# A change to a kernel

A Trainium2 kernel in raw Bass. Each change is traced through the code before it is run; then its result is given, and at the end why.

## The inputs

From the reference program:

~~~python
kernel_name = 'mk_seq_postln_d1_jaxref_r8_235fc1'
_drawn_inputs = setup_inputs
def setup_inputs(seed: int=0):
    np.random.seed(seed)
    _w = jnp.asarray
    def _L0_attn_setup():
        import jax, jax.numpy as jnp
        import numpy as np
        B, N, D, H = (4, 256, 128, 8)
        HD = D // H
        TEMPER = 1.0
        LN_EPS = 1e-05
        def _leaky(x):
            return jnp.where(x > 0, x, 0.01 * x)
        key = jax.random.key(seed)
        ks = jax.random.split(key, 6)
        return {'h': jax.random.normal(ks[0], (B, N, D), dtype=jnp.float32), 'Wl': jax.random.normal(ks[1], (D, D), dtype=jnp.float32) * D ** (-0.5), 'Wr': jax.random.normal(ks[2], (D, D), dtype=jnp.float32) * D ** (-0.5), 'att_l': jax.random.normal(ks[3], (1, HD), dtype=jnp.float32) * HD ** (-0.5), 'att_r': jax.random.normal(ks[4], (1, HD), dtype=jnp.float32) * HD ** (-0.5), 'Wf': jax.random.normal(ks[5], (D, D), dtype=jnp.float32) * D ** (-0.5), 'ln_gamma': jnp.ones((D,), dtype=jnp.float32), 'ln_beta': jnp.zeros((D,), dtype=jnp.float32)}
    _L0_attn_in = _L0_attn_setup()
    def _L0_ffn_setup():
        import jax, jax.numpy as jnp
        import numpy as np
        D_MODEL = 128
        D_HIDDEN = 512
        NUM_BANKS = 16
        NUM_SELECTED = 2
        key = jax.random.key(seed)
        ks = jax.random.split(key, 7)
        s = 0.02
        return {'tensor': jax.random.normal(ks[0], (4, 128, D_MODEL), dtype=jnp.float32), 'Wr': jax.random.normal(ks[1], (D_MODEL, NUM_BANKS), dtype=jnp.float32) * s, 'br': jnp.zeros((NUM_BANKS,), dtype=jnp.float32), 'W1': jax.random.normal(ks[2], (NUM_BANKS, D_MODEL, D_HIDDEN), dtype=jnp.float32) * s, 'b1': jnp.zeros((NUM_BANKS, D_HIDDEN), dtype=jnp.float32), 'W2': jax.random.normal(ks[3], (NUM_BANKS, D_HIDDEN, D_MODEL), dtype=jnp.float32) * s, 'b2': jnp.zeros((NUM_BANKS, D_MODEL), dtype=jnp.float32)}
    _L0_ffn_in = _L0_ffn_setup()
    _d = {'L0_attn_h': _L0_attn_in['h'], 'L0_attn_Wl': _L0_attn_in['Wl'], 'L0_attn_Wr': _L0_attn_in['Wr'], 'L0_attn_att_l': _L0_attn_in['att_l'], 'L0_attn_att_r': _L0_attn_in['att_r'], 'L0_attn_Wf': _L0_attn_in['Wf'], 'L0_attn_ln_gamma': _L0_attn_in['ln_gamma'], 'L0_attn_ln_beta': _L0_attn_in['ln_beta'], 'L0_ffn_Wr': _L0_ffn_in['Wr'], 'L0_ffn_br': _L0_ffn_in['br'], 'L0_ffn_W1': _L0_ffn_in['W1'], 'L0_ffn_b1': _L0_ffn_in['b1'], 'L0_ffn_W2': _L0_ffn_in['W2'], 'L0_ffn_b2': _L0_ffn_in['b2']}
    _x0 = _d['L0_attn_h']
    _d['L0_attn_h'] = jax.random.normal(jax.random.fold_in(jax.random.key(seed), 1), (8, 256, 128), dtype=_x0.dtype)
    del _x0
    return _d
def setup_inputs(seed=0):
    import zlib
    import numpy as np
    out = dict(_drawn_inputs(seed))
    spreads = {'L0_attn_ln_gamma': (1.0, 0.2),
     'L0_attn_ln_beta': (0.0, 0.1),
     'L0_ffn_br': (0.0, 0.619),
     'L0_ffn_b1': (0.0, 0.8),
     'L0_ffn_b2': (0.0, 0.625)}
    factors = {'L0_attn_Wl': 8.0,
     'L0_attn_att_l': 8.0,
     'L0_ffn_Wr': 3.81,
     'L0_ffn_W1': 7.143,
     'L0_ffn_W2': 5.526}
    for name, (base, spread) in spreads.items():
        noise = np.random.default_rng([zlib.crc32(name.encode()), seed]).standard_normal(out[name].shape)
        drawn = base * np.exp(spread * noise) if base else spread * noise
        out[name] = jnp.asarray(drawn.astype(out[name].dtype))
    for name, factor in factors.items():
        out[name] = (out[name] * factor).astype(out[name].dtype)
    return out
~~~

## The kernel

This version passes the check below. Parts that the changes do not touch are left out, as marked.

~~~python
import numpy as np
import concourse.bass as bass
from concourse import mybir
from contextlib import ExitStack
P = 128
B, N, D = 8, 256, 128
H, HD = 8, 16
E, F = 16, 512
TOK = B * N
NT = TOK // P
NLD = 4
TC = NT // NLD
# ... lines 13 to 16 left out
NHALF = 2
HB = B // NHALF
HW = HB * N
# ... lines 20 to 26 stand in the diff
REGION = TOK + P
XROWS = E * REGION
# ... lines 29 to 39 stand in the diff
        out[name] = (at, at + w)
        at += w
    return out, at
PCOLS0, PW0 = columns([("wr_t", D), ("wl_t", D), ("att_r", LANES), ("att_l", LANES), ("head_of", H), ("ident", P)])
# ... lines 44 to 50 stand in the diff
        lo, hi = CCOLS[name]
# ... lines 52 to 58 stand in the diff
    put("part", p)
    put("unfilled", P - p)
    put("eps", LN_EPS)
    put("bank_no", p)
    put("to_bank", p < e)
# ... lines 64 to 73 stand in the diff
    f32, bf16 = mybir.dt.float32, mybir.dt.bfloat16
    i32, u32 = mybir.dt.int32, mybir.dt.uint32
    ALU, ACT, AX = mybir.AluOpType, mybir.ActivationFunctionType, mybir.AxisListType.X
    ctx = ExitStack()
    with ctx:
        def sb(name, shape, dt=f32):
            return ctx.enter_context(nc.sbuf_tensor(name, shape, dt))
        def sem(name):
            return ctx.enter_context(nc.semaphore(name))
        par0, par, con = sb("par0", [P, PW0]), sb("par", [P, PW]), sb("con", [P, CWID])
        views = {}
# ... lines 85 to 87 left out
        h_sb = sb("h_sb", [P, NT, D])
        ht_sb = sb("ht_sb", [D, TOK])
# ... lines 90 to 92 left out
        b2_sb = sb("b2_sb", [P, E * D])
        ones = sb("ones", [P, P])
        ones_bf = sb("ones_bf", [P, P], bf16)
        before_bf = sb("before_bf", [P, P], bf16)
        h_beta = sb("h_beta", [P, NT, D])
        leaky = sb("leaky", [D, 2, NHALF, HW])
        leaky_r, leaky_l = leaky[:, 0, :, :], leaky[:, 1, :, :]
        neg_l = sb("neg_l", [D, NHALF, HW])
# ... lines 101 to 112 left out
        scale = sb("scale", [P, NHALF, N])
        z_sb = sb("z_sb", [P, NT, D])
        v_sb = sb("v_sb", [P, NT, D])
# ... lines 116 to 128 left out
        both = sb("both", [P, NT, E], bf16)
        exin = sb("exin", [P, NT, E + 1])
        exo = sb("exo", [P, NT, E + 1])
        esum = sb("esum", [P, NT])
        g12 = sb("g12", [P, NT * K2])
        rsel = sb("rsel", [P, TC, K2, E])
# ... lines 135 to 157 stand in the diff
        w1_now = sb("w1_now", [D, 2, F])
        hid = sb("hid", [P, 2, FC, P])
        yo = sb("yo", [P, DEPTH, D])
        first = sb("first", [P, 2])
        row_no = sb("row_no", [P, 2])
        std = sb("std", [P, NT + 1])
        last_mv = sb("last_mv", [P, NT, 2])
        last_rstd = sb("last_rstd", [P, NT])
        last_shift = sb("last_shift", [P, NT])
# ... lines 167 to 172 stand in the diff
        ps_r, ps_l, ps_sr, ps_sl, ps_small = bk[0:2], (bk[7], bk[6], bk[0], bk[1]), bk[2], bk[3], bk[4]
        ps_chunk = (bk[5], bk[6], bk[0], bk[1], bk[3])
        ps_lg, ps_rank = bk[7][:, 0:TC * E], bk[7][:, 128:128 + E * (TC + 1)]
        ps_count = bk[7][:, 128 + E * TC:128 + E * (TC + 1)]
        ps_table, ps_byq = (bk[4], bk[5]), (bk[2], bk[6])
        ps_gate = bk[7][:, 480:480 + E]
        ps_h, ps_x, ps_y = bk[0:2], bk[2], bk[3:5]
# ... lines 180 to 202 left out
        x1_ready, x1t_ready, x1t_copied, lg_ready, lg_read, both_ready, rank_ready, rank_read = (
            sem("x1_ready"), sem("x1t_ready"), sem("x1t_copied"), sem("lg_ready"), sem("lg_read"), sem("both_ready"),
            sem("rank_ready"), sem("rank_read"))
        slot_ready, pads_ready, pads_out = sem("slot_ready"), sem("pads_ready"), sem("pads_out")
        dispatched = [sem(f"dispatched{r}") for r in range(2)]
        ntl_ready, off_ready, hot_ready, hot_row_ready, rows_summed, by_q_summed, tiles_ready, by_q_ready, offs_read = (
            sem("ntl_ready"), sem("off_ready"), sem("hot_ready"), sem("hot_row_ready"), sem("rows_summed"),
# ... lines 210 to 215 stand in the diff
            sem("xt_done"), sem("xt_copied"), sem("dst_ready"), sem("first_link"), sem("row_no_link"))
        w1_ready, up_low, up_high, relu_dve, relu_act, down_done, yo_ready = (
            sem("w1_ready"), sem("up_low"), sem("up_high"), sem("relu_dve"), sem("relu_act"), sem("down_done"), sem("yo_ready"))
        ya_in = [sem(f"ya_in{j}") for j in range(NLD)]
        yb_in = [sem(f"yb_in{j}") for j in range(NLD)]
# ... lines 221 to 225 left out
        ya_v = y_rows[TOK:2 * TOK, :].rearrange("(p t) d -> p t d", t=NT)
        def tiles(j):
            return slice(TC * j, TC * (j + 1))
        def span(c):
            t0, n = CHUNKS[c]
# ... lines 231 to 250 stand in the diff
                sp.dma_start(ht_sb[:, j * CW:(j + 1) * CW], h_t[:, j * CW:(j + 1) * CW]).then_inc(ht_in[j], 16)
            def load_h(j):
                sp.dma_start(h_sb[:, tiles(j), :], h[:, tiles(j), :]).then_inc(h_in[j], 16)
            load_ht(0)
            load_ht(1)
            sp.wait_ge(ht_in[0], 16)
# ... lines 257 to 265 left out
            sp.dma_start(x_rows.rearrange("(e r) w -> r e w", r=REGION)[0:P, :, :],
                         pad_rows[:, :].unsqueeze(1).to_broadcast([P, E, W])).then_inc(pads_out, 16)
            sp.dma_start(b1_sb[:, :], b1[:, :]).then_inc(b_in, 16)
            for e in range(0, E, 4):
                sp.dma_start(w1_sb[:, e * F:(e + 4) * F], w1[:, e * F:(e + 4) * F]).then_inc(w_in, 16)
                sp.dma_start(w2_sb[:, e * F:(e + 4) * F], w2[:, e * F:(e + 4) * F]).then_inc(w_in, 16)
# ... lines 272 to 277 stand in the diff
                sp.wait_ge(dst_ready, q - DEPTH + 1)
                sp.dma_start(xg[:, k, :], x_rows[bass.ds(at, P), :]).then_inc(x_in[k], 16)
            sp.wait_ge(tiles_ready, 1)
            first_at = [address(q) for q in range(DEPTH)]
            sp.wait_ge(dispatched[0], 16 * K2 * CHUNKS[NCH - 1][0])
            for q, at in enumerate(first_at):
                sp.dma_start(xg[:, q, :], x_rows[bass.ds(at, P), :]).then_inc(x_in[q], 16)
            for q in range(DEPTH, QE):
# ... lines 286 to 296 stand in the diff
                sp.dma_start(ya[:, tiles(j), :], ya_v[:, tiles(j), :]).then_inc(ya_in[j], 16)
                sp.dma_start(yb[:, tiles(j), :], yb_v[:, tiles(j), :]).then_inc(yb_in[j], 16)
            for g, (t0, n) in enumerate(GROUPS):
                if g < NG - 1:
                    sp.wait_ge(res_act, g + 1)
# ... lines 302 to 306 left out
        def _(act):
# ... lines 308 to 310 left out
            def low(j):
                s, c = j // 2, j % 2
                act.wait_ge(fr_ready, j + 1)
                nc.scalar.activation(leaky_r[:, s, c * CW:(c + 1) * CW], ps_r[c][:, :], ACT.Copy,
                                     scale=SLOPE).then_inc(low_r_ready, 1)
# ... lines 316 to 321 left out
            def col_exp(s):
                act.wait_ge(negmax_ready, s + 1)
                nc.scalar.activation(col[:, s, :], ps_sr[:, 0:N], ACT.Exp, bias=negmax[:, s:s + 1],
                                     accum_out=tot[:, s:s + 1]).then_inc(col_ready, 1)
# ... lines 326 to 349 left out
            def norm1(c):
                t0, k, T = span(c)
                act.wait_ge(shift_ready[0], c + 1)
                for t in range(t0, t0 + k):
                    ins = nc.scalar.activation(z_sb[:, t, :], ps_chunk[c][:, (t - t0) * D:(t - t0 + 1) * D], ACT.Identity,
                                               scale=rstd[:, 0, t:t + 1], bias=shift[:, 0, t:t + 1])
# ... lines 356 to 358 left out
            def norm2(c):
                t0, k, T = span(c)
                act.wait_ge(shift_ready[1], c + 1)
                for t in range(t0, t0 + k):
                    ins = nc.scalar.activation(x1[:, t, :], v_sb[:, t, :], ACT.Identity, scale=rstd[:, 1, t:t + 1],
                                               bias=shift[:, 1, t:t + 1])
# ... lines 365 to 377 left out
            held = [act.alloc_register(f"act_bank{k}") for k in range(2)]
            def load_w1(q, k):
                act.reg_load(held[k % 2], bank[0:1, bass.ds(q, 1)])
                e = act.snap(held[k % 2], min_val=0, max_val=E - 1)
                nc.scalar.activation(w1_now[:, k % 2, :], w1_sb[:, bass.ds(e * F, F)], ACT.Copy).then_inc(w1_ready, 1)
# ... lines 383 to 407 stand in the diff
                act.wait_ge(last_mv_ready, g + 1)
                nc.scalar.activation(std[:, t0:t0 + n], last_mv[:, t0:t0 + n, 1], ACT.Sqrt,
                                     bias=views["eps"]).then_inc(std_ready, 1)
            def last_norm(g):
                t0, n = GROUPS[g]
                act.wait_ge(last_shift_ready, g + 1)
                for t in range(n):
                    ins = nc.scalar.activation(res[:, t0 + t, :], ps_acc[g][:, t * P:(t + 1) * P], ACT.Identity,
                                               scale=last_rstd[:, t0 + t:t0 + t + 1],
                                               bias=last_shift[:, t0 + t:t0 + t + 1])
# ... lines 418 to 423 left out
        def _(pool):
# ... lines 425 to 432 left out
            nc.gpsimd.tensor_copy(pad_rows[:, D:D + 1], views["part"]).then_inc(pads_ready, 1)
            nc.gpsimd.tensor_copy(before_bf[:, :], views["before"]).then_inc(before_ready, 1)
            nc.gpsimd.tensor_copy(x1_rows[:, :, D:D + 1], views["token"].unsqueeze(2)).then_inc(tags_ready, 1)
            def subtract(j):
# ... lines 437 to 473 left out
        def _(dve):
            links = [0]
            def link(ins):
                links[0] += 1
                ins.then_inc(dve_link, 1)
                dve.wait_ge(dve_link, links[0])
# ... lines 480 to 560 left out
            def logits(c):
# ... lines 562 to 564 left out
                for t in range(t0, t0 + k):
                    ins = nc.vector.scalar_tensor_tensor(lg[:, t, :], ps_lg[:, E * (t - t0):E * (t - t0 + 1)],
# ... lines 567 to 583 left out
            def rank(c):
# ... lines 585 to 587 left out
                ins = nc.vector.tensor_tensor(
# ... lines 589 to 595 left out
                nc.vector.tensor_reduce(slot[:, K2 * t0:K2 * (t0 + k)],
                                        rsel[:, 0:k, :, :].rearrange("p t k e -> p (t k) e"), AX,
                                        ALU.max).then_inc(slot_ready, 1)
                if r >= 0:
                    nc.vector.scalar_tensor_tensor(junk_e[:, r, :], ps_count[0:E, :], 1.0, views["ident"][0:E, 0:E],
# ... lines 601 to 661 stand in the diff
            scale_(0); centre_gate(0); spread_high(0); moments1(0); scores_r(1); scaling1(0); moments1(1); affine(0)
            scaling1(1); moments2(0); moments1(2); turn_col(1); scaling2(0); affine(1); scaling1(2); moments2(1)
# ... lines 664 to 669 left out
            nc.vector.tensor_tensor(exin[:, :, E:E + 1], top[:, :, 1:2], top[:, :, 0:1],
                                    ALU.subtract).then_inc(exin_ready, 1)
            def gates():
                g = g12[:, :].rearrange("p (t k) -> p t k", k=K2)
                dve.wait_ge(exo_ready, 1)
# ... lines 675 to 701 stand in the diff
                nc.vector.scalar_tensor_tensor(row_no[:, 0:n], first[:, 0:n], float(TOK), tags[:, k:k + n, 0],
                                               ALU.mult, ALU.add).then_inc(row_no_link, n)
            def index(q, k, n=2):
                dve.wait_ge(row_no_link, q + n)
                nc.vector.tensor_tensor(dst[:, bass.ds(q, n)], row_no[:, 0:n], past[:, bass.ds(q, n)],
                                        ALU.add).then_inc(dst_ready, n)
# ... lines 708 to 712 left out
            relu_low(0, 0, 1)
            copy_xt(1, 1)
# ... lines 715 to 721 stand in the diff
                    copy_xt(q + 2, k + 2)
                more = not known(q) or q + 1 < Q
                n = 2 if not known(q) or q + 2 < Q else 1
                if k % 2:
                    index_first(q + 1, (k + 1) % DEPTH, n)
                if more:
                    relu_low(q + 1, k + 1, 0)
                if k % 2:
                    index_row(q + 1, (k + 1) % DEPTH, n)
                if more:
                    relu_low(q + 1, k + 1, 1)
                if k % 2:
                    index(q + 1, (k + 1) % DEPTH, n)
                add_b2(q, k, i)
            loop(dve, step)
            def last_moments(g):
                t0, n = GROUPS[g]
                dve.wait_ge(acc_done, g + 1)
                for t in range(n):
                    ins = nc.vector.bn_stats(last_bst[:, t0 + t, :], ps_acc[g][:, t * P:(t + 1) * P])
                link(ins)
# ... lines 743 to 763 left out
        def _(pe):
            ident = views["ident"]
# ... lines 766 to 897 left out
            def offsets(r):
                pe.wait_ge(ntl_ready, r + 1)
# ... lines 900 to 906 stand in the diff
                lo, hi = TABLE_COLS[r]
                n = hi - lo
                pe.wait_ge(hot_row_ready, r + 1)
                for u in range(1 + r):
                    nc.tensor.matmul(ps_table[r][:, 64 + u * n:64 + (u + 1) * n], ones[0:E, :], hot_row[:, u, lo:hi],
# ... lines 912 to 914 left out
            def tables(r):
                lo, hi = TABLE_COLS[r]
# ... lines 917 to 932 left out
            scores_r(1); mix(1); left(3); mix(2); turn_col(1); turn(0); scores_l(1); logits(0); turn(1); pool_h(1)
            rank(0); turn(2); apart(1); logits(1); carry_h(3); cross(1); rank(1); mix(3); logits(2); carry_h(4)
# ... lines 935 to 948 stand in the diff
                        if c == 0:
# ... lines 950 to 968 stand in the diff
            for _ in range(IDLE):
                nc.tensor.matmul(ps_x[:, 0:P], ident, ident, start=True, stop=True)
# ... lines 971 to 982 stand in the diff
                if g == 3:
                    pe.wait_ge(relu_dve, 2 * Q)
                    pe.wait_ge(relu_act, Q)
                nc.tensor.matmul(ps_acc[g][:, 0:n * P].rearrange("p (t d) -> p t d", t=n), ident, x1[:, t0:t0 + n, :],
# ... lines 987 to 998 left out
def kernel(L0_attn_h, L0_attn_Wl, L0_attn_Wr, L0_attn_att_l, L0_attn_att_r, L0_attn_Wf, L0_attn_ln_gamma,
# ... lines 1000 to 1005 left out
    h, wl, wr, att_l, att_r, wf, gamma, beta, gw, gb, w1, b1, w2, b2 = a
    def rows(v):
# ... lines 1008 to 1015 left out
    ins = {
        "h": h.reshape(NHALF, HB, 2, P, D).transpose(3, 0, 2, 1, 4).reshape(P, NT, D),
        "h_t": h.reshape(TOK, D).T,
        "first_params": np.concatenate([wr.T, wl.T, head_lanes(att_r), head_lanes(att_l), head_of, np.eye(P, dtype=np.float32)],
                                       axis=1),
        "params": np.concatenate([wf.T, rows(gamma), rows(beta), gw, rows(gb)], axis=1),
# ... lines 1022 to 1027 left out
    ins = {k: np.ascontiguousarray(v) for k, v in ins.items()}
# ... lines 1029 to 1031 left out
    x_rows = nc.dram_tensor("x_rows", (XROWS, W), mybir.dt.float32, kind="Internal").ap()
# ... lines 1033 to 1037 left out
~~~

## The check

Each version is built for the chip and then run in the instruction-level simulator with its race detector on. The run must end, and the outputs must be finite and agree with the reference within bounds. A version can fail by a data race, a semaphore race, a deadlock, NaN or inf, wrong values, a read of memory that it has not written, or a refusal by the build. The simulator fills memory that was never written with NaN and refuses most reads of bytes that still belong to an earlier tile. The race detector takes semaphore waits and drains, with what follows from them, as order. Queue order serves between TensorE's matmuls and transposes, except in the row-tile case below; on another engine it does not order a compute instruction's write after an earlier compute instruction's read, whatever the distance. It also counts as data races, when nothing orders them, two engines on one PSUM bank and 32-partition quadrant, reads included; two matmuls from different row tiles of one tiling mode into one bank and quadrant; and two Pool instructions in which different Q7 cores both read or both write the same 16 partitions, the cores being counted from each operand's start partition. A wait on an engine's compute instruction covers its earlier compute instructions. Most reads of SBUF or PSUM bytes last written under another tensor's name are refused, padding included.

## Change 1, to the kernel above

~~~diff
--- before.py
+++ after.py
@@ -20,7 +20,10 @@
 LANES = 32
 FC = F // P
 K2 = 2
-Q = (TOK * K2 + E * (P - 1)) // P
+S = P // 2
+FULL = TOK * K2 // P
+Q = FULL + E // 2
+QC = FULL + E
 QE = 8
 LN_EPS = 1e-5
 SLOPE = 0.01
@@ -29,11 +32,10 @@
 W = D + 2
 DEPTH = 4
 YROWS = K2 * TOK
-DIAG_FROM = 12
 IDLE = 9
 GROUPS = ((0, 4), (4, 4), (8, 4), (12, 2), (14, 2))
 NG = len(GROUPS)
-TABLE_COLS = ((0, QE), (QE, Q))
+TABLE_COLS = ((0, QE), (QE, QC))
 def columns(widths):
     at, out = 0, {}
     for name, w in widths:
@@ -44,7 +46,8 @@
 PCOLS, PW = columns([("wf_t", D), ("gamma", D), ("beta", D), ("gate_w", E), ("gate_b", E)])
 CCOLS, CWID = columns([("before", P), ("token", NT), ("iota_e", E), ("part", 1), ("unfilled", 1), ("eps", 1),
                        ("bank_no", P), ("to_bank", E), ("upto_bank", E), ("full_floor", E), ("tile_floor", E),
-                       ("tile", Q), ("tile_rows", Q), ("first_row", 1), ("end_row", 1), ("row0", E)])
+                       ("half_floor", E), ("tile", QC), ("place", QC), ("tile_rows", QC), ("minus_size", QC),
+                       ("first_row", 1), ("unfilled_half", 1), ("row0", E)])
 def shape_constants():
     c = np.zeros((P, CWID), np.float32)
     def put(name, a):
@@ -52,7 +55,9 @@
         c[:, lo:hi] = a
     p = np.arange(P)[:, None]
     e = np.arange(E)[None]
-    q = np.arange(Q)[None]
+    q = np.arange(QC)[None]
+    half = np.maximum(q - FULL, 0)
+    later = (q >= QE) * np.minimum(q, FULL) - QE * (q >= QE)
     put("before", p < np.arange(P)[None])
     put("token", NT * p + np.arange(NT)[None])
     put("iota_e", e)
@@ -64,10 +69,14 @@
     put("upto_bank", p <= e)
     put("full_floor", P * e + 2 * P - 0.5 + REGION * p)
     put("tile_floor", P * e + P + REGION * p)
-    put("tile", q - QE * (q >= QE))
-    put("tile_rows", P * (q - QE * (q >= QE)))
+    put("half_floor", P * e + P + S + REGION * p)
+    at = np.where(q < QE, q, later + half // 2)
+    put("tile", at)
+    put("place", later + half)
+    put("tile_rows", P * at + S * (half % 2))
+    put("minus_size", np.where(q < FULL, -P, -S))
     put("first_row", REGION * p + P)
-    put("end_row", -P)
+    put("unfilled_half", P - p % S)
     put("row0", REGION * e + P)
     return c
 def routed_block(nc, h, h_t, first_params, params, consts, w1, w2, b1, b2, out, x_rows, y_rows):
@@ -135,23 +144,28 @@
         slot = sb("slot", [P, NT * K2], i32)
         pad_rows = sb("pad_rows", [P, W])
         cnt = sb("cnt", [E, 2])
-        ntl = sb("ntl", [E, 2])
-        rest = sb("rest", [E, 2])
+        ntl = sb("ntl", [E, 3])
+        rest = sb("rest", [E, 3])
         done = sb("done", [E, 1])
-        offs = sb("offs", [E, 2, 2])
+        offs = sb("offs", [E, 2, 4])
         lead = sb("lead", [E, 2])
         base_row = sb("base_row", [E, 2])
-        last_row = sb("last_row", [E, 1])
-        junk_e = sb("junk_e", [E, 2, E])
-        from_q = sb("from_q", [E, Q])
-        hot = sb("hot", [E, Q])
-        want = sb("want", [E, Q])
-        at_row = sb("at_row", [E, 2, Q])
-        hot_row = sb("hot_row", [E, 2, Q])
-        by_q = sb("by_q", [P, FC + 1, Q + 1])
+        twice = sb("twice", [E, 1])
+        place = sb("place", [E, 1])
+        half_at = sb("half_at", [E, 2])
+        junk_e = sb("junk_e", [E, 3, E])
+        from_q = sb("from_q", [E, QC])
+        full_hot = sb("full_hot", [E, QC])
+        half_hot = sb("half_hot", [E, 2, QC])
+        hot = sb("hot", [E, QC])
+        want = sb("want", [E, 2, QC])
+        at_row = sb("at_row", [E, 2, QC])
+        hot_row = sb("hot_row", [E, 2, QC])
+        by_q = sb("by_q", [P, FC, QC])
+        bank_at = sb("bank_at", [P, Q + 1])
         past = sb("past", [P, Q + 1])
-        tile_row = sb("tile_row", [1, Q], i32)
-        bank = sb("bank", [1, Q + DEPTH], i32)
+        tile_row = sb("tile_row", [1, QC], i32)
+        bank = sb("bank", [1, QC], i32)
         dst = sb("dst", [P, Q + 1], i32)
         xg = sb("xg", [P, DEPTH, W])
         xt = sb("xt", [D, 2, P])
@@ -167,6 +181,11 @@
         last_bst = sb("last_bst", [P, NT, 6])
         diag = leaky[:, :, :, :].rearrange("p a s (t d) -> p (a s t) d", d=P)
         tags = xg[:, :, D:W]
+        homes = [t[:, F * m:F * (m + 1)] for t in
+                 (z_sb[:, :, :].rearrange("p t d -> p (t d)"), v_sb[:, :, :].rearrange("p t d -> p (t d)"),
+                  neg_l[:, :, :].rearrange("p s w -> p (s w)"), h_sb[:, :, :].rearrange("p t d -> p (t d)"),
+                  ht_sb[:, :], h_beta[:, :, :].rearrange("p t d -> p (t d)")) for m in range(NT * D // F)]
+        w1_pair, w2_pair = (homes[0::3], homes[1::3]), homes[2::3]
         x1 = x1_rows[:, :, 0:D]
         ya, yb, res = h_sb, ht_sb[:, :].rearrange("p (t d) -> p t d", d=D), h_beta
         bk = [ctx.enter_context(nc.psum_tensor(f"bank{i}", [P, 512], f32)) for i in range(8)]
@@ -210,6 +229,7 @@
             sem("by_q_summed"), sem("tiles_ready"), sem("by_q_ready"), sem("offs_read"))
         exin_ready, exo_ready, gates_ready, diag_ready = (
             sem("exin_ready"), sem("exo_ready"), sem("gates_ready"), sem("diag_ready"))
+        pair_in = [sem(f"pair_in{j}") for j in range(Q - FULL)]
         x_in = [sem(f"x_in{k}") for k in range(DEPTH)]
         scattered = [sem(f"scattered{k}") for k in range(DEPTH)]
         xt_done, xt_copied, dst_ready, first_link, row_no_link = (
@@ -231,20 +251,22 @@
             return t0, n, slice(t0, t0 + n)
         def by_tile(a, n):
             return a[:, 0:n * D].rearrange("p (t d) -> p t d", t=n)
-        def loop(engine, step, cuts=()):
-            full = Q // DEPTH
-            for q in range(QE):
-                step(q, q % DEPTH, q // DEPTH, 0)
-            bounds = (QE // DEPTH,) + tuple(cuts) + (full,)
-            for n, (lo, hi) in enumerate(zip(bounds, bounds[1:])):
-                if lo < hi:
-                    with engine.Fori(lo, hi) as i:
-                        for k in range(DEPTH):
-                            step(DEPTH * i + k, k, i, n)
-            for q in range(DEPTH * full, Q):
-                step(q, q % DEPTH, full, len(bounds) - 1)
         def known(q):
             return isinstance(q, int)
+        def pair(q):
+            return known(q) and q >= FULL
+        def column(q, u):
+            return FULL + 2 * (q - FULL) + u
+        def halves(u):
+            return slice(S * u, S * (u + 1))
+        def loop(engine, step):
+            for q in range(QE):
+                step(q, q % DEPTH, q // DEPTH)
+            with engine.Fori(QE // DEPTH, FULL // DEPTH - 1) as i:
+                for k in range(DEPTH):
+                    step(DEPTH * i + k, k, i)
+            for q in range(FULL - DEPTH, Q):
+                step(q, q % DEPTH, q // DEPTH)
         @block.sync
         def _(sp):
             def load_ht(j):
@@ -272,6 +294,15 @@
             sp.dma_start(b2_sb[:, :], b2[:, :]).then_inc(w_in, 16)
             def address(q):
                 return sp.value_load(tile_row[0:1, bass.ds(q, 1)], min_val=0, max_val=E * REGION - P)
+            def expert(q, u):
+                return sp.value_load(bank[0:1, column(q, u):column(q, u) + 1], min_val=0, max_val=E - 1)
+            def load_pair(m):
+                j, n = m // 3, m % 3
+                e = expert(FULL + j, min(n, 1))
+                if n < 2:
+                    sp.dma_start(w1_pair[n][j], w1[:, bass.ds(e * F, F)]).then_inc(pair_in[j], 16)
+                else:
+                    sp.dma_start(w2_pair[j], w2[:, bass.ds(e * F, F)]).then_inc(pair_in[j], 16)
             def fetch(q, k):
                 at = address(q)
                 sp.wait_ge(xt_done, q - DEPTH + 1)
@@ -286,11 +317,16 @@
                 fetch(q, q % DEPTH)
             sp.wait_ge(tiles_ready, 2)
             sp.wait_ge(dispatched[1], 16 * K2 * CHUNKS[NCH - 1][1])
-            with sp.Fori(QE // DEPTH, Q // DEPTH) as i:
-                for k in range(DEPTH):
-                    fetch(DEPTH * i + k, k)
-            for q in range(DEPTH * (Q // DEPTH), Q):
+            for q in range(QE, FULL):
                 fetch(q, q % DEPTH)
+                load_pair(q - QE)
+            for q in range(FULL, Q):
+                at = [address(column(q, u)) for u in range(2)]
+                sp.wait_ge(xt_done, q - DEPTH + 1)
+                sp.wait_ge(dst_ready, q - DEPTH + 1)
+                for u in range(2):
+                    sp.dma_start(xg[halves(u), q % DEPTH, :],
+                                 x_rows[bass.ds(at[u], S), :]).then_inc(x_in[q % DEPTH], 16)
             for k in range(DEPTH):
                 sp.wait_ge(scattered[k], 16 * len(range(k, Q, DEPTH)))
             for j in range(NLD):
@@ -383,25 +419,31 @@
             def relu_high(q, k):
                 act.wait_ge(up_high, q + 1)
                 for c in range(FC // 2, FC):
-                    ins = nc.scalar.activation(hid[:, k % 2, c, :], ps_h[1][:, (c % 2) * P:(c % 2 + 1) * P], ACT.Relu,
-                                               bias=by_q[:, c, bass.ds(q, 1)])
+                    if pair(q):
+                        for u in range(2):
+                            lo = (c % 2) * P + S * u
+                            ins = nc.scalar.activation(hid[:, k % 2, c, halves(u)], ps_h[1][:, lo:lo + S], ACT.Relu,
+                                                       bias=by_q[:, c, column(q, u):column(q, u) + 1])
+                    else:
+                        ins = nc.scalar.activation(hid[:, k % 2, c, :], ps_h[1][:, (c % 2) * P:(c % 2 + 1) * P],
+                                                   ACT.Relu, bias=by_q[:, c, bass.ds(q, 1)])
                 ins.then_inc(relu_act, 1)
             act.wait_ge(w_in, 16 * (E // 2 + 1))
             act.wait_ge(tiles_ready, 1)
             load_w1(0, 0)
-            def step(q, k, i, part):
+            def step(q, k, i):
                 if known(q) and q == 0:
                     act.wait_ge(by_q_ready, 1)
                 if known(q) and q == QE - 1:
                     act.wait_ge(by_q_ready, 2)
                     act.wait_ge(gates_ready, 1)
-                if not known(q) or q + 1 < Q:
+                if not known(q) or q + 1 < FULL:
                     load_w1(q + 1, k + 1)
                 relu_high(q, k)
-                if part == 1:
-                    nc.scalar.activation(diag[:, bass.ds(q - DIAG_FROM, 1), :].rearrange("p o d -> p (o d)"),
-                                         views["ident"], ACT.Copy, scale=g12[:, bass.ds(q - DIAG_FROM, 1)])
-            loop(act, step, (DIAG_FROM // DEPTH, (DIAG_FROM + NT * K2) // DEPTH))
+                if not known(q) or q >= QE:
+                    nc.scalar.activation(diag[:, bass.ds(q - QE, 1), :].rearrange("p o d -> p (o d)"),
+                                         views["ident"], ACT.Copy, scale=g12[:, bass.ds(q - QE, 1)])
+            loop(act, step)
             nc.scalar.activation(std[:, NT:NT + 1], views["eps"], ACT.Sqrt).then_inc(diag_ready, 1)
             def last_dev(g):
                 t0, n = GROUPS[g]
@@ -601,61 +643,88 @@
                                                    ALU.mult, ALU.mult, accum_out=cnt[:, r:r + 1]).then_inc(rank_read, 1)
             def count(r):
                 dve.wait_ge(rank_read, EARLY + 1 + r)
-                link(nc.vector.scalar_tensor_tensor(junk_e[:, r, :], views[("full_floor", "tile_floor")[r]][0:E, :],
-                                                    cnt[:, r:r + 1], ones[0:E, 0:E], ALU.is_lt, ALU.mult,
-                                                    accum_out=ntl[:, r:r + 1]))
                 if r == 0:
-                    nc.vector.tensor_copy(rest[:, r:r + 1], ntl[:, r:r + 1]).then_inc(ntl_ready, 1)
-                else:
-                    nc.vector.tensor_tensor(rest[:, r:r + 1], ntl[:, r:r + 1], done[:, :],
-                                            ALU.subtract).then_inc(ntl_ready, 1)
+                    link(nc.vector.scalar_tensor_tensor(junk_e[:, 0, :], views["full_floor"][0:E, :], cnt[:, 0:1],
+                                                        ones[0:E, 0:E], ALU.is_lt, ALU.mult, accum_out=ntl[:, 0:1]))
+                    nc.vector.tensor_copy(rest[:, 0:1], ntl[:, 0:1]).then_inc(ntl_ready, 1)
+                else:
+                    nc.vector.scalar_tensor_tensor(junk_e[:, 1, :], views["half_floor"][0:E, :], cnt[:, 1:2],
+                                                   ones[0:E, 0:E], ALU.is_lt, ALU.mult, accum_out=ntl[:, 1:2])
+                    link(nc.vector.scalar_tensor_tensor(junk_e[:, 2, :], views["tile_floor"][0:E, :], cnt[:, 1:2],
+                                                        ones[0:E, 0:E], ALU.is_lt, ALU.mult, accum_out=ntl[:, 2:3]))
+                    nc.vector.tensor_tensor(rest[:, 1:2], ntl[:, 1:2], done[:, :], ALU.subtract)
+                    nc.vector.tensor_tensor(rest[:, 2:3], ntl[:, 2:3], ntl[:, 1:2], ALU.subtract).then_inc(ntl_ready, 1)
             def offsets(r):
                 lo, hi = TABLE_COLS[r]
                 dve.wait_ge(off_ready, r + 1)
-                link(nc.vector.tensor_copy(offs[:, r, :], ps_table[r][0:E, 0:2]))
                 iota = views["tile"][0:E, lo:hi]
-                link(nc.vector.tensor_scalar(from_q[:, lo:hi], iota, offs[:, r, 0:1], None, ALU.is_ge))
                 if r == 0:
+                    link(nc.vector.tensor_copy(offs[:, r, 0:2], ps_table[r][0:E, 0:2]))
+                    link(nc.vector.tensor_scalar(from_q[:, lo:hi], iota, offs[:, r, 0:1], None, ALU.is_ge))
                     nc.vector.scalar_tensor_tensor(hot[:, lo:hi], iota, offs[:, r, 1:2], from_q[:, lo:hi], ALU.is_lt,
                                                    ALU.mult, accum_out=done[:, :]).then_inc(hot_ready, 1)
                     link(nc.vector.scalar_tensor_tensor(base_row[:, r:r + 1], offs[:, r, 0:1], -float(P),
                                                         views["first_row"][0:E, :], ALU.mult, ALU.add))
                 else:
-                    nc.vector.scalar_tensor_tensor(hot[:, lo:hi], iota, offs[:, r, 1:2], from_q[:, lo:hi], ALU.is_lt,
-                                                   ALU.mult).then_inc(hot_ready, 1)
-                    link(nc.vector.tensor_tensor(lead[:, r:r + 1], offs[:, r, 0:1], done[:, :], ALU.subtract))
-                    nc.vector.tensor_tensor(last_row[:, :], cnt[:, r:r + 1], views["end_row"][0:E, :], ALU.add)
+                    nc.vector.tensor_scalar(half_at[:, 0:1], ntl[:, 1:2], float(P), None, ALU.mult)
+                    link(nc.vector.tensor_copy(offs[:, r, :], ps_table[r][0:E, 0:4]))
+                    nc.vector.tensor_scalar(twice[:, :], offs[:, r, 3:4], 2.0, -float(FULL - QE), ALU.mult, ALU.add)
+                    nc.vector.tensor_scalar(from_q[:, lo:hi], iota, offs[:, r, 0:1], None, ALU.is_ge)
+                    nc.vector.tensor_tensor(lead[:, r:r + 1], offs[:, r, 0:1], done[:, :], ALU.subtract)
+                    link(nc.vector.scalar_tensor_tensor(half_at[:, 1:2], half_at[:, 0:1], views["first_row"][0:E, :],
+                                                        rest[:, 2:3], ALU.add, ALU.mult))
+                    nc.vector.scalar_tensor_tensor(place[:, :], twice[:, :], offs[:, r, 3:4], offs[:, r, 2:3], ALU.max,
+                                                   ALU.add)
+                    nc.vector.scalar_tensor_tensor(full_hot[:, lo:hi], iota, offs[:, r, 1:2], from_q[:, lo:hi],
+                                                   ALU.is_lt, ALU.mult)
                     link(nc.vector.scalar_tensor_tensor(base_row[:, r:r + 1], lead[:, r:r + 1], -float(P),
                                                         views["first_row"][0:E, :], ALU.mult, ALU.add))
+                    at = views["place"][0:E, lo:hi]
+                    nc.vector.tensor_scalar(half_hot[:, 0, lo:hi], at, place[:, :], rest[:, 2:3], ALU.is_equal, ALU.mult)
+                    nc.vector.tensor_scalar(half_hot[:, 1, lo:hi], at, place[:, :], half_at[:, 1:2], ALU.is_equal,
+                                            ALU.mult)
+                    link(nc.vector.scalar_tensor_tensor(want[:, 0, lo:hi], views["tile_rows"][0:E, lo:hi],
+                                                        base_row[:, r:r + 1], full_hot[:, lo:hi], ALU.add, ALU.mult))
+                    nc.vector.tensor_tensor(hot[:, lo:hi], full_hot[:, lo:hi], half_hot[:, 0, lo:hi],
+                                            ALU.add).then_inc(hot_ready, 1)
             def rows(r):
                 lo, hi = TABLE_COLS[r]
-                rows_q = views["tile_rows"][0:E, lo:hi]
                 dve.wait_ge(hot_ready, r + 1)
                 if r == 0:
-                    link(nc.vector.tensor_scalar(at_row[:, 0, lo:hi], rows_q, base_row[:, r:r + 1], None, ALU.add))
+                    link(nc.vector.tensor_scalar(at_row[:, 0, lo:hi], views["tile_rows"][0:E, lo:hi],
+                                                 base_row[:, r:r + 1], None, ALU.add))
                     nc.vector.tensor_tensor(hot_row[:, 0, lo:hi], at_row[:, 0, lo:hi], hot[:, lo:hi],
                                             ALU.mult).then_inc(hot_row_ready, 1)
                 else:
-                    nc.vector.tensor_scalar(want[:, lo:hi], rows_q, base_row[:, r:r + 1], None, ALU.add)
-                    link(nc.vector.tensor_scalar(at_row[:, 0, lo:hi], rows_q, base_row[:, r:r + 1], last_row[:, :],
-                                                 ALU.add, ALU.min))
-                    link(nc.vector.scalar_tensor_tensor(at_row[:, 1, lo:hi], at_row[:, 0, lo:hi], float(P),
-                                                        want[:, lo:hi], ALU.add, ALU.subtract))
-                    nc.vector.tensor_tensor(hot_row[:, :, lo:hi], at_row[:, :, lo:hi],
-                                            hot[:, lo:hi].unsqueeze(1).to_broadcast([E, 2, hi - lo]),
-                                            ALU.mult).then_inc(hot_row_ready, 1)
+                    nc.vector.tensor_tensor(want[:, 1, lo:hi], want[:, 0, lo:hi], half_hot[:, 1, lo:hi], ALU.add)
+                    link(nc.vector.scalar_tensor_tensor(at_row[:, 0, lo:hi], views["minus_size"][0:E, lo:hi], cnt[:, r:r + 1],
+                                                        hot[:, lo:hi], ALU.add, ALU.mult))
+                    link(nc.vector.tensor_tensor(hot_row[:, 0, lo:hi], at_row[:, 0, lo:hi], want[:, 1, lo:hi], ALU.min))
+                    link(nc.vector.tensor_tensor(at_row[:, 1, lo:hi], hot_row[:, 0, lo:hi], want[:, 1, lo:hi],
+                                                 ALU.subtract))
+                    nc.vector.scalar_tensor_tensor(hot_row[:, 1, lo:hi], hot[:, lo:hi], float(P), at_row[:, 1, lo:hi],
+                                                   ALU.mult, ALU.add).then_inc(hot_row_ready, 1)
             def tables(r):
                 lo, hi = TABLE_COLS[r]
                 n = hi - lo
                 dve.wait_ge(rows_summed, r + 1)
                 nc.vector.tensor_copy(tile_row[:, lo:hi], ps_table[r][0:1, 64:64 + n])
                 nc.vector.tensor_copy(bank[:, lo:hi], ps_table[r][0:1, 160:160 + n]).then_inc(tiles_ready, 1)
-                if r:
-                    nc.vector.tensor_scalar(past[:, lo:hi], ps_table[r][:, 64 + n:64 + 2 * n], views["unfilled"],
+                if r == 0:
+                    nc.vector.tensor_copy(bank_at[:, lo:hi], ps_table[r][:, 160:160 + n])
+                else:
+                    at, whole = 64 + n, FULL - lo
+                    nc.vector.tensor_scalar(past[:, lo:FULL], ps_table[r][:, at:at + whole], views["unfilled"],
                                             float(K2 * TOK), ALU.is_lt, ALU.mult)
-                nc.vector.tensor_copy(by_q[:, FC, lo:hi], ps_table[r][:, 160:160 + n])
+                    nc.vector.tensor_copy(bank_at[:, lo:FULL], ps_table[r][:, 160:160 + whole])
+                    for u in range(2):
+                        nc.vector.tensor_scalar(past[halves(u), FULL:Q],
+                                                ps_table[r][halves(u), at + whole + u:at + n:2],
+                                                views["unfilled_half"][halves(u), :], float(K2 * TOK), ALU.is_lt, ALU.mult)
+                        nc.vector.tensor_copy(bank_at[halves(u), FULL:Q],
+                                              ps_table[r][halves(u), 160 + whole + u:160 + n:2])
                 dve.wait_ge(by_q_summed, r + 1)
-                nc.vector.tensor_copy(by_q[:, 0:FC, lo:hi],
+                nc.vector.tensor_copy(by_q[:, :, lo:hi],
                                       ps_byq[r][:, 0:FC * n].rearrange("p (c q) -> p c q", c=FC)
                                       ).then_inc(by_q_ready, 1)
             leaky(0); leaky(1); scores_r(0); leaky(2); turn_col(0); scores_l(0); leaky(3); pool_h(0); apart(0)
@@ -675,27 +744,43 @@
                 link(nc.vector.tensor_reduce(esum[:, :], exo[:, :, 0:E], AX, ALU.add))
                 link(nc.vector.reciprocal(g[:, :, 0], esum[:, :]))
                 nc.vector.tensor_tensor(g[:, :, 1], exo[:, :, E], g[:, :, 0], ALU.mult).then_inc(gates_ready, 1)
-            held = [dve.alloc_register(f"dve_bank{k}") for k in range(2)]
+            held = [dve.alloc_register(f"dve_bank{k}") for k in range(4)]
             def copy_xt(q, k):
                 dve.wait_ge(xt_done, q + 1)
                 nc.vector.tensor_copy(xt[:, k % 2, :], ps_x[:, 0:P]).then_inc(xt_copied, 1)
             def relu_low(q, k, c):
                 if c == 0:
                     dve.wait_ge(up_low, q + 1)
-                nc.vector.tensor_scalar(hid[:, k % 2, c, :], ps_h[0][:, c * P:(c + 1) * P],
-                                        by_q[:, c, bass.ds(q, 1)], 0.0, ALU.add, ALU.max).then_inc(relu_dve, 1)
+                if pair(q):
+                    for u in range(2):
+                        lo = c * P + S * u
+                        ins = nc.vector.tensor_scalar(hid[:, k % 2, c, halves(u)], ps_h[0][:, lo:lo + S],
+                                                      by_q[:, c, column(q, u):column(q, u) + 1], 0.0, ALU.add, ALU.max)
+                    ins.then_inc(relu_dve, 1)
+                else:
+                    nc.vector.tensor_scalar(hid[:, k % 2, c, :], ps_h[0][:, c * P:(c + 1) * P],
+                                            by_q[:, c, bass.ds(q, 1)], 0.0, ALU.add, ALU.max).then_inc(relu_dve, 1)
             def add_b2(q, k, i):
-                dve.reg_load(held[k % 2], bank[0:1, bass.ds(q, 1)])
-                e = dve.snap(held[k % 2], min_val=0, max_val=E - 1)
+                banks = []
+                for u in range(1 + pair(q)):
+                    reg = held[2 * (k % 2) + u]
+                    dve.reg_load(reg, bank[0:1, bass.ds(column(q, u) if pair(q) else q, 1)])
+                    banks.append(dve.snap(reg, min_val=0, max_val=E - 1))
                 dve.wait_ge(down_done, q + 1)
                 if not known(q) or q >= DEPTH:
                     dve.wait_ge(scattered[k], 16 * i)
-                nc.vector.tensor_tensor(yo[:, k, :], ps_y[k % 2][:, 0:D], b2_sb[:, bass.ds(e * D, D)],
-                                        ALU.add).then_inc(yo_ready, 1)
+                if pair(q):
+                    for u, e in enumerate(banks):
+                        ins = nc.vector.tensor_tensor(yo[halves(u), k, :], ps_y[k % 2][halves(u), 0:D],
+                                                      b2_sb[halves(u), bass.ds(e * D, D)], ALU.add)
+                    ins.then_inc(yo_ready, 1)
+                else:
+                    nc.vector.tensor_tensor(yo[:, k, :], ps_y[k % 2][:, 0:D], b2_sb[:, bass.ds(banks[0] * D, D)],
+                                            ALU.add).then_inc(yo_ready, 1)
             def index_first(q, k, n=2):
                 if not known(q) or q:
                     dve.wait_ge(dst_ready, q)
-                nc.vector.tensor_tensor(first[:, 0:n], tags[:, k:k + n, 1], by_q[:, FC, bass.ds(q, n)],
+                nc.vector.tensor_tensor(first[:, 0:n], tags[:, k:k + n, 1], bank_at[:, bass.ds(q, n)],
                                         ALU.is_equal).then_inc(first_link, n)
             def index_row(q, k, n=2):
                 dve.wait_ge(first_link, q + n)
@@ -715,7 +800,7 @@
             index_first(0, 0)
             index_row(0, 0)
             index(0, 0)
-            def step(q, k, i, part):
+            def step(q, k, i):
                 if known(q) and q == 2:
                     gates()
                 if not known(q) or q + 2 < Q:
@@ -900,7 +985,12 @@
                 if r:
                     pe.wait_ge(tiles_ready, r)
                     pe.wait_ge(by_q_ready, r)
-                nc.tensor.matmul(ps_table[r][0:E, 0:1], views["to_bank"][0:E, :], rest[:, r:r + 1], start=True, stop=True)
+                if r == 0:
+                    nc.tensor.matmul(ps_table[r][0:E, 0:1], views["to_bank"][0:E, :], rest[:, 0:1], start=True, stop=True)
+                else:
+                    nc.tensor.matmul(ps_table[r][0:E, 3:4], ones[0:E, 0:E], rest[:, 1:2], start=True, stop=True)
+                    nc.tensor.matmul(ps_table[r][0:E, 2:3], views["to_bank"][0:E, :], rest[:, 2:3], start=True, stop=True)
+                    nc.tensor.matmul(ps_table[r][0:E, 0:1], views["to_bank"][0:E, :], rest[:, 1:2], start=True, stop=True)
                 nc.tensor.matmul(ps_table[r][0:E, 1:2], views["upto_bank"][0:E, :], rest[:, r:r + 1], start=True,
                                  stop=True).then_inc(off_ready, 1)
             def rows(r):
@@ -935,14 +1025,19 @@
             mix(4); rank(2); turn(3); logits(3); rank(3); turn(4); logits(4); offsets(0); rank(4); tables(0)
             rows(0); offsets(1); tables(1); rows(1)
             held = [pe.alloc_register(f"pe_bank{k}") for k in range(2)]
+            def rows_in(q, i):
+                return 16 * (i + 1) if not pair(q) else 16 * (i + 1) + 16 * (q // DEPTH + 1 - FULL // DEPTH)
             def turn_x(q, k, i):
-                pe.wait_ge(x_in[k % DEPTH], 16 * (i + 1))
+                pe.wait_ge(x_in[k % DEPTH], rows_in(q, i))
                 if not known(q) or q:
                     pe.wait_ge(xt_copied, q)
                 nc.tensor.transpose(ps_x[:, 0:P], xg[:, k % DEPTH, 0:D], ident).then_inc(xt_done, 1)
             def up(q, k):
                 pe.wait_ge(xt_copied, q + 1)
-                pe.wait_ge(w1_ready, q + 1)
+                if pair(q):
+                    pe.wait_ge(pair_in[q - FULL], 16 * 3)
+                else:
+                    pe.wait_ge(w1_ready, q + 1)
                 for c in range(FC):
                     half = c // 2
                     if not known(q) or q:
@@ -950,19 +1045,30 @@
                             pe.wait_ge(relu_dve, 2 * q)
                         if c == FC // 2:
                             pe.wait_ge(relu_act, q)
-                    ins = nc.tensor.matmul(ps_h[half][:, (c % 2) * P:(c % 2 + 1) * P],
-                                           w1_now[:, k % 2, c * P:(c + 1) * P], xt[:, k % 2, :], start=True,
-                                           stop=True)
+                    if pair(q):
+                        for u in range(2):
+                            lo = (c % 2) * P + S * u
+                            ins = nc.tensor.matmul(ps_h[half][:, lo:lo + S], w1_pair[u][q - FULL][:, c * P:(c + 1) * P],
+                                                   xt[:, k % 2, halves(u)], start=True, stop=True)
+                    else:
+                        ins = nc.tensor.matmul(ps_h[half][:, (c % 2) * P:(c % 2 + 1) * P],
+                                               w1_now[:, k % 2, c * P:(c + 1) * P], xt[:, k % 2, :], start=True,
+                                               stop=True)
                     if c % 2:
                         ins.then_inc((up_low, up_high)[half], 1)
             def down(q, k):
                 e = pe.snap(held[k % 2], min_val=0, max_val=E - 1)
                 pe.wait_ge(relu_dve, 2 * (q + 1))
+                rows = halves(0) if pair(q) else slice(0, P)
                 for c in range(FC):
                     if c == FC // 2:
                         pe.wait_ge(relu_act, q + 1)
-                    ins = nc.tensor.matmul(ps_y[k % 2][:, 0:D], hid[:, k % 2, c, :],
+                    ins = nc.tensor.matmul(ps_y[k % 2][rows, 0:D], hid[:, k % 2, c, rows],
                                            w2_sb[:, bass.ds(e * F + c * P, P)], start=c == 0, stop=c == FC - 1)
+                    if pair(q):
+                        ins = nc.tensor.matmul(ps_y[k % 2][halves(1), 0:D], hid[:, k % 2, c, halves(1)],
+                                               w2_pair[q - FULL][:, c * P:(c + 1) * P], start=c == 0,
+                                               stop=c == FC - 1, tile_position=(0, S))
                 ins.then_inc(down_done, 1)
             pe.wait_ge(w_in, 16 * (E // 2 + 1))
             pe.wait_ge(by_q_ready, 2)
@@ -971,12 +1077,12 @@
             turn_x(0, 0, 0)
             up(0, 0)
             turn_x(1, 1, 0)
-            def step(q, k, i, part):
+            def step(q, k, i):
                 if not known(q) or q + 2 < Q:
                     turn_x(q + 2, k + 2, i + (k + 2) // DEPTH)
                 if not known(q) or q + 1 < Q:
                     up(q + 1, k + 1)
-                pe.reg_load(held[k % 2], bank[0:1, bass.ds(q, 1)])
+                pe.reg_load(held[k % 2], bank[0:1, bass.ds(column(q, 0) if pair(q) else q, 1)])
                 down(q, k)
             loop(pe, step)
             for g, (t0, n) in enumerate(GROUPS):
~~~

### Trace

1. Hunks in order.
- Constants: S=64, FULL=2048·2/128=32, Q=32+8=40 (was 47), QC=48; `DIAG_FROM` removed; `TABLE_COLS`=((0,8),(8,48)), so n=40 for r=1.
- New constant columns `half_floor`, `place`, `minus_size`, `unfilled_half`; `end_row` removed.
- SBUF: wider `ntl`, `rest`, `offs`, `junk_e`; new `bank_at`, `half_hot`, `full_hot`; `by_q` loses row FC; `bank` is [1,48].
- `homes`: 24 slices of 512 columns inside `z_sb`, `v_sb`, `neg_l`, `h_sb`, `ht_sb`, `h_beta`.
- Semaphores `pair_in[0..7]`; `loop` now has q 0..7 static, Fori(2,7) for q 8..27, q 28..39 static.
- SP: `load_pair` DMAs, an unrolled fetch loop, two half fetches per pair tile.
- ACT: split `relu_high`, `load_w1` only below FULL, `diag` written at q−8.
- DVE: `count`, `offsets`, `rows`, `tables` rebuilt; split `relu_low` and `add_b2`; four registers.
- PE: three `offsets` matmuls into `ps_table[1]`, `rows_in`, pair `up` and `down`.

2. Does `x_in` count right? Slot k receives 16 from each of q=k, k+4, …, k+28, so 128 after q<32. Pair tile q=32 adds two DMAs: 160. `rows_in(32,8)`=16·9+16·(8+1−8)=160. Tile q=36 gives 192, and `rows_in(36,9)`=160+32=192. Both waits take the full count of both DMAs. In the Fori the largest `turn_x` argument is 27+2=29, below FULL, so `pair` being false for a register q is right.

3. Does `pair_in` count right? `load_pair(m)` runs for m=0..23, with j=m//3, so each `pair_in[j]` gets three DMAs and reaches 48. `pe.wait_ge(pair_in[q - FULL], 16 * 3)` waits on the full count. `down(q)` reads `w2_pair[q-FULL]` later on the same PE queue, behind that wait. No partial count is waited on.

4. Do the other counters hold?
- `w1_ready`: 1 plus `load_w1` for q=0..30 gives 32; the last non-pair `up(31)` needs 32.
- `relu_dve` still rises once per c, and `relu_act`, `yo_ready`, `down_done` once per tile.
- `diag` indices q−8 run 0..31 for q=8..39, matching NT·K2=32. `gates_ready` is waited at q=7, ahead of the first write.
- `dst_ready`: 2 from `index(0)`, then 2 at each odd q up to 37 gives 40. At q=39, n=1 and `index(40, …)` uses column 40 of `bank_at`, `past`, `dst`, all [P,41].

5. Is column 40 of `bank_at` written? `tables` writes `bank_at[:, 0:8]`, `[:, 8:32]` and `[halves(u), 32:40]`. `index_first(q + 1, …)` at q=39 is guarded by `if k % 2` only, and 39%4=3. It reads `bank_at[:, ds(40,1)]`, which no printed line writes. In the passing code Q=47 and the last q=46 has k=2, so no index ran there; q=45 gave `index_first(46, 2, n)` with 47<47 false, n=1, column 46, which was written. The new Q is even, so the last step is odd and the index chain runs one tile beyond the end.

6. Following q=39. First `dve.wait_ge(dst_ready, 40)` is met by step 4's count. Then the instruction reads `tags[:, 0:1, 1]` (k=(3+1)%4=0) and `bank_at[:, 40]`. `bank_at` is a new name, and the diff shows all its writers, since the kernel says untouched parts are the ones omitted; no memset of it appears. `past[:, 40]` is likewise outside `past[:, lo:FULL]` and `past[halves(u), FULL:Q]`. The initial write of `past[:, 0:8]` is in lines left out and its width is unknown. So `bank_at[:, 40]` is read unwritten: its bytes are NaN-filled, or belonged to another tensor. `is_equal` against NaN gives 0, and `dst[:, 40]` has no printed reader, so the output need not be affected. The read itself is certain on every schedule, in the last DVE step. The slot-0 `tags` read is of tile 36's rows, already waited for, with no later fetch into that slot.

7. Are the `homes` free when SP overwrites them? The first `load_pair(0)` follows `tiles_ready`≥2, `dispatched[1]`, and `fetch(8)` with `xt_done`≥5, `dst_ready`≥5. `z_sb` is written by `norm1` and `v_sb` read by ACT `norm2`, which produces `x1`. `dispatched` follows the scatter of `x1` rows for all chunks (`dispatched[0]` and `[1]`), and `tiles_ready` follows `rank(4)` and `logits(4)`. `neg_l`, `ht_sb`, `h_sb`, `h_beta` feed the attention, whose results lead to `x1`. Their readers (Pool's `subtract`, `pool_h`, `carry_h`) are left out; the printed chain covers the readers that feed `x1`.

8. Are the later users ordered after the pair weights? `ya`=`h_sb` and `yb`=`ht_sb` are loaded after `scattered[k]` reaches 160 for all k, which follows `yo_ready`, `down_done` of q=39 and so every pair matmul. `res`=`h_beta` is written by `last_norm` after `ps_acc` matmuls, which come later on PE than `down(39)` reading `homes[23]`. The views keep each tensor's own name, so no foreign-name read arises.

9. PSUM layout of `ps_table[1]`: columns 0:4 offsets, 64:104 and 104:144 rows, 160:200 banks, with no overlap. `ps_byq[1]` needs 4·40=160 columns of 512. The four offset matmuls each use `start=True, stop=True`; the Trainium skill (PSUM — Partial Sum Buffer) says a first matmul clears bits and leaves data, so columns 0..3 survive.

10. Do the two groups in `ps_y` disturb each other? Partitions 0:64 and 64:128 are different quadrants, which that same page calls independent. Both use all 128 rows, so they are column tiles, and `tile_position=(0, 64)` equals the output's start partition. `add_b2` reads `ps_y[halves(u)]` and `b2_sb[halves(u)]`, one PSUM input, same partitions.

11. DVE neighbours in `offsets(1)`: `half_at[:,0]` and `offs` are covered by the first link; `twice`, `from_q`, `lead` by the second; `place`, `full_hot`, `base_row` by the third; `half_hot`, `want[:,0]` by the fourth. `rest[:,2:3]` is covered through `ntl_ready` and `off_ready`. In `rows(1)` each read has a link or `hot_ready` before it.

12. Do the tiles fit? With R=`offs[3]` remaining full tiles, `place`=max(2R−24, R)+rank. Column `place` is q−8 below 32 and 24+half above. For R≤24 the maximum is R, and halves start at place R; at most 16 halves end by place 39, inside the 40 columns. A half placed in a full column reads 128 rows with `minus_size` −128. A remainder above 64 counts as full by `half_floor`, so R can exceed 24; `full_hot` then spans both columns of a pair through `tile`=24+half//2 and `tile_rows`+64, and 2R−24 skips them. For R above 24, each remainder above 64 or each half costs at most 64 spare rows, so 32+8 tiles suffice. An empty column sums to row 0 and bank 0, in range.

13. Weighing. Counters, aliasing, PSUM groups and routing close on printed lines. The one fault found is step 6: the last DVE step reads `bank_at[:, 40]`, never written, on every schedule. The check lists a read of unwritten memory as a failure. The extra column in [P, Q+1] and the earlier [P, FC+1, Q+1] shape leave room for an initialisation in omitted lines, but `bank_at` is new and none is added for it. The forecast is a refused read of unwritten memory, with a pass possible if the NaN is merely consumed by `is_equal`.

Verdict before the run: it reads memory that it has not written, or goes out of bounds (chance of passing: 27 in 100).

### Result

The version read memory that it had not written, or went out of bounds.

~~~text
RuntimeError: Attempt to read data for sbuf tensor bank_at (id: 76) accessed memory that's uninitialized
~~~

## Trying a fix

Steps 5 and 6 found it: the message's `bank_at` is read at column 40 by `index_first(q + 1, ...)` at q=39, with Q=40. The repair ends all three index calls at Q; filling a column would keep a dead tile.

~~~diff
--- before.py
+++ after.py
@@ -808,13 +808,13 @@
                 more = not known(q) or q + 1 < Q
                 n = 2 if not known(q) or q + 2 < Q else 1
-                if k % 2:
+                if k % 2 and more:
                     index_first(q + 1, (k + 1) % DEPTH, n)
                 if more:
                     relu_low(q + 1, k + 1, 0)
-                if k % 2:
+                if k % 2 and more:
                     index_row(q + 1, (k + 1) % DEPTH, n)
                 if more:
                     relu_low(q + 1, k + 1, 1)
-                if k % 2:
+                if k % 2 and more:
                     index(q + 1, (k + 1) % DEPTH, n)
                 add_b2(q, k, i)
~~~

At q=39 `more` is false, so no column 40 is read; for a register q it stays true. The step at q=37 still makes columns 38 and 39, and `dst_ready` ends at 40, one per tile, while the printed SP waits need at most 36. A left-out wait for 41 would deadlock, which is unlikely. The larger risk is a race on the reused `homes` or a wrong half-tile value that the first fault hid. A pass is more likely than not. Chance of passing: 77 in 100.

The patched version passed the check.

The run confirms that the patch ends the refused read and that no other fault the check looks for was hidden behind it; the patched version was not run on a chip. It cures the fault by removing the index of a tile that does not exist, adds no wait and gives up nothing of the change. The three guards were tested together. The forecast's wait for 41 was a guess at left-out lines; the pass rules it out.

## Why change 1 failed

The rule comes from the check: most reads of unwritten memory fail the run, whether or not the value is used later.

The same lines stand in the passing kernel. Q = (4096 + 2032) // 128 = 47 protected them: the last step, q = 46, had k = 2, and q = 45 indexed column 46, which was written.

On a chip (not run) the stale value would reach `dst` column 40, which no printed line reads; the scatter is left out, so harm is unlikely but not settled.

The trace in hindsight. Steps 5 and 6 decide the case, and they hold. The result settles step 13's two doubts: no omitted line initialises the column, and the read is refused outright, not absorbed by `is_equal`. Step 6's second suspect read, `past[:, 40]`, which it left open because the first write of `past` is not printed, goes with the same guard in the patched version. Steps 7 and 8 rested partly on left-out lines (the attention readers, the scatter, the waits before `res`); the patched version keeps `homes` and passed the race detector.

To carry over. When a change alters a loop's trip count, rerun the last trips of the unchanged look-ahead code, above all calls guarded by parity such as `if k % 2`, and check that each column read at `q + 1` has a writer. A spare column in a shape like `[P, Q + 1]` keeps the read in bounds but does not fill it.
